# A change to a kernel

A Trainium2 kernel in Tile for eight cores. Each change is traced through the code before it is run; then its result is given, and at the end why.

## The inputs

From the reference program:

~~~python
kernel_name = 'mk_seq_preln_d1_jaxref_r4_6215c9'
~~~

The reference program's inputs, by name, type and shape, before any split over the cores:

~~~text
L0_attn_x: bfloat16 [8, 1024, 256]
L0_attn_in_proj_w: bfloat16 [1024, 256]
L0_attn_conv_w: bfloat16 [512, 512, 4]
L0_attn_conv_b: bfloat16 [512]
L0_attn_dt_w: bfloat16 [512, 512]
L0_attn_dt_b: bfloat16 [512]
L0_attn_A_log: bfloat16 [512, 16]
L0_attn_D: bfloat16 [512]
L0_attn_B_w: bfloat16 [16, 512]
L0_attn_C_w: bfloat16 [16, 512]
L0_attn_out_w: bfloat16 [256, 512]
L0_ffn_gate_w: bfloat16 [8, 256]
L0_ffn_w_gate: bfloat16 [8, 256, 352]
L0_ffn_w_up: bfloat16 [8, 256, 352]
L0_ffn_w_down: bfloat16 [8, 352, 256]
L0_ffn_sw_gate: bfloat16 [256, 352]
L0_ffn_sw_up: bfloat16 [256, 352]
L0_ffn_sw_down: bfloat16 [352, 256]
L0_ffn_shared_gate_w: bfloat16 [1, 256]
~~~

## The kernel

This version passes the check below.

~~~python
from contextlib import ExitStack, nullcontext
from concourse import mybir
from concourse.masks import make_identity
OP = mybir.AluOpType
ACT = mybir.ActivationFunctionType
BF = mybir.dt.bfloat16
F32 = mybir.dt.float32
C8 = ("core_a", "core_b", "hbm")
GROUPS = [list(range(8))]
T, DM, DI, NS = 1024, 256, 512, 16
YS = 3
MANUAL = {mybir.EngineType.Activation, mybir.EngineType.DVE, mybir.EngineType.PE}
SIZES = (384, 384, 256)
STARTS = (0, 384, 768)
NCH = len(SIZES)
LM = max(SIZES)
E, I = 8, 352
ITS = [(0, 128), (128, 128), (256, 96)]
EPS_A, EPS_B = 1.078125, 9.275972843170166e-07
EXPM5 = 0.006737946999085467
def input_shard_spec():
    return {"L0_attn_x": (C8, None, None)}
def kernel(tc, ins, outs):
    nc = tc.nc
    V, S, G, PE, SP = nc.vector, nc.scalar, nc.gpsimd, nc.tensor, nc.sync
    g = {k.split("_", 1)[1]: v for k, v in ins.items()}
    x_d = g["attn_x"]
    with ExitStack() as st:
        const = st.enter_context(tc.sbuf_pool(name="const", bufs=1))
        chk = st.enter_context(tc.sbuf_pool(name="chk", bufs=2))
        ring = st.enter_context(tc.sbuf_pool(name="ring", bufs=4))
        wk = st.enter_context(tc.sbuf_pool(name="wk", bufs=2))
        sm = st.enter_context(tc.sbuf_pool(name="sm", bufs=2))
        ident = const.tile([128, 128], BF, name="ident")
        make_identity(nc, ident[:])
        load_cm = tc.sbuf_pool(name="load", bufs=1)
        load = load_cm.__enter__()
        ps0_cm = tc.psum_pool(name="ps0", bufs=8)
        ps0 = ps0_cm.__enter__()
        def pst(shape, dt=F32):
            return ps0.tile(list(shape), dt, name="ps0_t", tag="ps0_t")
        cw = []
        for a in range(4):
            t = load.tile([128, DI * 4], BF, name=f"cw{a}")
            cw.append(t)
        xs = const.tile([128, 8, DM], BF, name="xs")
        def ld_cw(a):
            SP.dma_start(out=cw[a][:], in_=g["attn_conv_w"][a * 128:(a + 1) * 128, :, :].rearrange("o i k -> o (i k)"))
        ld_cw(0)
        SP.dma_start(out=xs[:], in_=x_d[0, :, :].rearrange("(a p) c -> p a c", p=128))
        ipx = load.tile([128, 4, DM], BF, name="ipx")
        SP.dma_start(out=ipx[:], in_=g["attn_in_proj_w"][0:DI, :].rearrange("(a p) c -> p a c", p=128))
        ld_cw(1)
        small = load.tile([128, 3, 4], BF, name="small")
        with nc.allow_non_contiguous_dma("per-channel vectors"):
            for k, nm in enumerate(("attn_conv_b", "attn_dt_b", "attn_D")):
                SP.dma_start(out=small[:, k, :], in_=g[nm][:].rearrange("(a p) -> p a", p=128))
        ld_cw(2)
        ld_cw(3)
        dtw = load.tile([128, 4, DI], BF, name="dtw")
        SP.dma_start(out=dtw[:], in_=g["attn_dt_w"][:, :].rearrange("(a p) i -> p a i", p=128))
        bcw = load.tile([32, DI], BF, name="bcw")
        SP.dma_start(out=bcw[0:16, :], in_=g["attn_B_w"][:, :])
        SP.dma_start(out=bcw[16:32, :], in_=g["attn_C_w"][:, :])
        alog = load.tile([128, 4, NS], BF, name="alog")
        SP.dma_start(out=alog[:], in_=g["attn_A_log"][:, :].rearrange("(a p) n -> p a n", p=128))
        ipz = load.tile([128, 4, DM], BF, name="ipz")
        SP.dma_start(out=ipz[:], in_=g["attn_in_proj_w"][DI:2 * DI, :].rearrange("(a p) c -> p a c", p=128))
        ow = load.tile([128, 2, DI], BF, name="ow")
        SP.dma_start(out=ow[:], in_=g["attn_out_w"][:, :].rearrange("(a p) i -> p a i", p=128))
        gw = load.tile([9, DM], BF, name="gw")
        SP.dma_start(out=gw[0:8, :], in_=g["ffn_gate_w"][:, :])
        SP.dma_start(out=gw[8:9, :], in_=g["ffn_shared_gate_w"][:, :])
        last_act, manual = [None], [False]
        def act(*args, **kw):
            if manual[0]:
                S.activation(*args, **kw)
                return
            with tc.issue_after(last_act[0]) if last_act[0] is not None else nullcontext():
                i = S.activation(*args, **kw)
            last_act[0] = i.ins if hasattr(i, "ins") else i
        mhalf = const.tile([128, 8], F32, name="mhalf")
        V.memset(mhalf[:], -0.5)
        pre = load.tile([128, 1], F32, name="pre")
        act(pre[:], mhalf[:, 0:1], ACT.Exp)
        zer = const.tile([1, 128], BF, name="zer")
        V.memset(zer[:], 0.0)
        NBM = LM // 64
        duT = [const.tile([65, NBM, 128], BF, name=f"duT{i}") for i in range(6)]
        Bd = [const.tile([65, NBM, NS, 64], BF, name=f"Bd{i}") for i in range(2)]
        eps = load.tile([1, 2, 384], BF, name="eps")
        V.memset(eps[:, 0, :], EPS_A)
        V.memset(eps[:, 1, :], EPS_B)
        xnT = const.tile([128, 2, 3 + T], BF, name="xnT")
        V.memset(xnT[:, :, 0:3], 0.0)
        hl = const.tile([128, 4, NS], BF, name="hl")
        zs = const.tile([128, 4, T], BF, name="zs")
        for i in range(6):
            if i < 2:
                SP.dma_start(out=Bd[i][64:65, :, :, :].rearrange("p a b c -> p (a b c)").rearrange("p (x y) -> p x y", y=384),
                            in_=eps[:, 1, :].unsqueeze(1).to_broadcast([1, 16, 384]))
            SP.dma_start(out=duT[i][64:65, :, :].rearrange("p a c -> p (a c)").rearrange("p (x y) -> p x y", y=384),
                        in_=eps[:, 0, :].unsqueeze(1).to_broadcast([1, 2, 384]))
        def ln_stats(mv, src):
            stt = sm.tile([128, 6], F32, name="stt")
            V.bn_stats(stt[:], src)
            V.bn_aggr(mv, stt[:])
        def ln_rstd(mv, n):
            rs = sm.tile([128, n], F32, name="rs", padded_shape=[128, 4])
            ve = sm.tile([128, n], F32, name="ve", padded_shape=[128, 4])
            V.tensor_scalar(ve[:], mv[:, 0:n, 1], 1e-5, None, OP.add)
            G.tensor_tensor(rs[:], ve[:], mhalf[:, 0:n], OP.pow)
            return rs
        def ln1(lo, hi, pst):
            mv = sm.tile([128, 4, 2], F32, name="mv")
            for tt in range(lo, hi):
                ln_stats(mv[:, tt - lo, :], xs[:, tt, :])
            rs = ln_rstd(mv, hi - lo)
            for tt in range(lo, hi):
                xn = wk.tile([128, DM], BF, name="xn", bufs=3)
                V.tensor_scalar(xn[:], xs[:, tt, :], mv[:, tt - lo, 0:1], rs[:, tt - lo:tt - lo + 1], OP.subtract, OP.mult)
                pt = pst((128, 2, 128), BF)
                for cc_ in range(2):
                    PE.transpose(pt[:, cc_, :], xn[:, cc_ * 128:(cc_ + 1) * 128], ident[:])
                a = tt * 128 + 3
                S.copy(xnT[:, :, a:a + 128], pt[:])
        smf = const.tile([128, 3, 4], F32, name="smf")
        wcv = const.tile([128, 8, DI], BF, name="wcv")
        bcT = const.tile([128, 4, 32], BF, name="bcT")
        dtT = const.tile([128, 4, DI], BF, name="dtT")
        def conv(c, o, u, ps_, later=None):
            t0, L = STARTS[c], SIZES[c]
            pu = ps_((128, L))
            n = 0
            for k in range(4):
                for cc_ in range(2):
                    PE.matmul(pu[:], lhsT=wcv[:, cc_ * 4 + k, o * 128:(o + 1) * 128], rhs=xnT[:, cc_, t0 + k:t0 + k + L],
                              start=(n == 0), stop=(n == 7))
                    n += 1
            def evac():
                S.activation(u[:, o, :], pu[:], ACT.Identity, bias=smf[:, 0, o:o + 1])
            if later is None:
                evac()
            else:
                later(1, evac)
        def new_u(c):
            return chk.tile([128, 4, SIZES[c]], BF, name="u", padded_shape=[128, 4, LM])
        warm = pst((128, 128))
        for _ in range(28):
            PE.matmul(warm[:], lhsT=ident[:], rhs=ident[:], start=True, stop=True)
        u0 = new_u(0)
        for a in range(4):
            cwT = load.tile([128, 4, 4, 128], BF, name="cwT", bufs=2)
            for k in range(4):
                p0 = pst((128, 4, 128), BF)
                for ib in range(4):
                    PE.transpose(p0[:, ib, :], cw[a][:].rearrange("o (i k) -> o i k", k=4)[:, ib * 128:(ib + 1) * 128, k], ident[:])
                (V.tensor_copy if k % 2 else S.copy)(cwT[:, k, :, :], p0[:])
            for c in range(2):
                p1 = pst((128, 4, 128))
                for k in range(4):
                    for ib in range(4):
                        PE.matmul(p1[:, k, :], lhsT=ipx[:, ib, c * 128:(c + 1) * 128], rhs=cwT[:, k, ib, :],
                                  start=(ib == 0), stop=(ib == 3))
                (V.tensor_copy if c else S.copy)(wcv[:, c * 4:c * 4 + 4, a * 128:(a + 1) * 128], p1[:])
            if a == 0:
                ln1(0, 3, pst)
                V.tensor_copy(smf[:], small[:])
            else:
                conv(0, a - 1, u0, pst)
        for ib in range(4):
            p2 = pst((128, DI), BF)
            for a in range(4):
                PE.transpose(p2[:, a * 128:(a + 1) * 128], dtw[:, a, ib * 128:(ib + 1) * 128], ident[:])
            V.tensor_copy(dtT[:, ib, :], p2[:])
        conv(0, 3, u0, pst)
        p5 = pst((128, 4, 32), BF)
        for ib in range(4):
            PE.transpose(p5[:, ib, :], bcw[:, ib * 128:(ib + 1) * 128], ident[0:32, 0:32])
        V.tensor_copy(bcT[:], p5[:])
        hdtb = const.tile([128, 4], F32, name="hdtb")
        V.tensor_scalar(hdtb[:], smf[:, 1, :], 0.5, None, OP.mult)
        An = const.tile([128, 4, NS], F32, name="An")
        act(An[:], alog[:], ACT.Exp)
        mx = load.tile([128, 1], F32, name="mx")
        V.tensor_reduce(mx[:], An[:].rearrange("p a n -> p (a n)"), mybir.AxisListType.X, OP.max)
        big = load.tile([128, 2], BF, name="big")
        V.memset(big[:, 1:2], 1.0)
        V.tensor_scalar(big[:, 0:1], mx[:], 5.0, None, OP.is_gt)
        pf = pst((1, 1))
        PE.matmul(pf[:], lhsT=big[:, 0:1], rhs=big[:, 1:2], start=True, stop=True)
        flag = const.tile([1, 1], mybir.dt.int32, name="flag")
        V.tensor_scalar(flag[:], pf[:], 0.5, None, OP.is_gt)
        clip_on = nc.values_load(flag[0:1, 0:1], engines=(mybir.EngineType.DVE,), min_val=0, max_val=1)
        V.tensor_scalar(An[:], An[:], -1.0, None, OP.mult)
        dD = const.tile([128, 4, 128], BF, name="dD")
        for a in range(4):
            V.tensor_scalar(dD[:, a, :], ident[:], smf[:, 2, a:a + 1], None, OP.mult)
        zT = const.tile([128, 2, DI], BF, name="zT")
        owT = const.tile([128, 4, DM], BF, name="owT")
        gT = const.tile([128, 2, 9], BF, name="gT")
        def late_consts():
            for c in range(2):
                p4 = ps((128, 4, 128), BF)
                for a in range(4):
                    PE.transpose(p4[:, a, :], ipz[:, a, c * 128:(c + 1) * 128], ident[:])
                S.copy(zT[:, c, :], p4[:].rearrange("p a b -> p (a b)"))
            for ib in range(4):
                p4 = ps((128, 2, 128), BF)
                for a in range(2):
                    PE.transpose(p4[:, a, :], ow[:, a, ib * 128:(ib + 1) * 128], ident[:])
                S.copy(owT[:, ib, :], p4[:].rearrange("p a b -> p (a b)"))
            p6 = ps((128, 2, 16), BF)
            for c in range(2):
                PE.transpose(p6[:, c, 0:9], gw[:, c * 128:(c + 1) * 128], ident[0:9, 0:9])
            S.copy(gT[:], p6[:, :, 0:9])
        ps0_cm.__exit__(None, None, None)
        psw = st.enter_context(tc.psum_pool(name="psw", bufs=3, reuse_waits="tile"))
        psb = st.enter_context(tc.psum_pool(name="psb", bufs=2, reuse_waits="tile"))
        psy = st.enter_context(tc.psum_pool(name="psy", bufs=1, reuse_waits="tile"))
        pso = st.enter_context(tc.psum_pool(name="pso", bufs=1, reuse_waits="tile"))
        c_d = nc.dram_tensor("c_scr", [NCH, 16, LM], BF)
        w_d = nc.dram_tensor("w_scr", [NCH, 9, LM], BF)
        def ps(shape, dt=F32):
            return psw.tile(list(shape), dt, name="psm_t", tag="psm_t", bufs=2)
        def psa(shape, dt=F32):
            return psw.tile(list(shape), dt, name="psa_t", tag="psa_t", bufs=1)
        class Steps:
            def __init__(self):
                self.t, self.q = 0, []
            def later(self, lag, fn):
                self.q.append((self.t + lag, fn))
            def tick(self):
                self.t += 1
                due = [f for w, f in self.q if w <= self.t]
                self.q = [(w, f) for w, f in self.q if w > self.t]
                for f in due:
                    f()
        chunks = [dict(Cb={}, dt={}) for _ in range(NCH)]
        def load_c(c, q):
            L = SIZES[c]
            t = chk.tile([128, 4, L], BF, name=f"cb{q}", bufs=1, padded_shape=[128, 4, LM])
            SP.dma_start(out=t[:], in_=c_d[c, q * 4:q * 4 + 4, 0:L].unsqueeze(0).to_broadcast([128, 4, L]))
            chunks[c]["Cb"][q] = t
        def mk_bd(c, n0, nn, eng):
            NB = SIZES[c] // 64
            btk = chunks[c]["btk"]
            eng.tensor_tensor(Bd[c % 2][0:64, 0:NB, n0:n0 + nn, :],
                              btk[:, :, n0:n0 + nn].unsqueeze(3).to_broadcast([64, NB, nn, 64]),
                              ident[0:64, 0:64].unsqueeze(1).unsqueeze(1).to_broadcast([64, NB, nn, 64]), OP.mult)
        def mk_dt(c, o, later, lag=1):
            d, L = chunks[c], SIZES[c]
            NB = L // 64
            u = d["u"]
            pd = psa((128, L))
            for k in range(4):
                PE.matmul(pd[:], lhsT=dtT[:, k, o * 128:(o + 1) * 128], rhs=u[:, k, :], start=(k == 0), stop=(k == 3))
            def tanh():
                th = wk.tile([128, L], F32, name="th", padded_shape=[128, LM])
                S.activation(th[:], pd[:], ACT.Tanh, bias=hdtb[:, o:o + 1], scale=0.5)
                if c == 0 and o == 0:
                    V.tensor_scalar(th[:], th[:], 0.5, 0.5, OP.mult, OP.add)
                else:
                    S.activation(th[:], th[:], ACT.Copy, bias=0.5, scale=0.5)
                def mul():
                    dt = chk.tile([128, L], F32, name="dt", bufs=5, padded_shape=[128, LM])
                    d["dt"][o] = dt
                    V.tensor_scalar(dt[:], th[:], 1e-4, 1.0, OP.max, OP.min)
                    du = wk.tile([128, L], BF, name="du", padded_shape=[128, LM])
                    V.tensor_tensor(du[:], dt[:], u[:, o, :], OP.mult)
                    def tr():
                        pt = psa((64, NB, 128), BF)
                        for tb in range(NB):
                            PE.transpose(pt[:, tb, :], du[:, tb * 64:(tb + 1) * 64], ident[:])
                        later(lag, lambda: S.copy(duT[(c * 4 + o) % 6][0:64, 0:NB, :], pt[:]))
                    later(lag, tr)
                later(2 * lag, mul)
            later(lag, tanh)
        def mk_b(c, later):
            d, L = chunks[c], SIZES[c]
            NB, u = L // 64, d["u"]
            pbt = psa((64, NB, NS))
            for tb in range(NB):
                for k in range(4):
                    PE.matmul(pbt[:, tb, :], lhsT=u[:, k, tb * 64:(tb + 1) * 64], rhs=bcT[:, k, 0:16], start=(k == 0), stop=(k == 3))
            def ev():
                d["btk"] = wk.tile([64, NB, NS], BF, name="btk", padded_shape=[64, NBM, NS])
                V.tensor_copy(d["btk"][:], pbt[:])
            later(1, ev)
        def mk_c(c, later):
            d, L = chunks[c], SIZES[c]
            pb = psa((16, L))
            for k in range(4):
                PE.matmul(pb[:], lhsT=bcT[:, k, 16:32], rhs=d["u"][:, k, :], start=(k == 0), stop=(k == 3))
            def ev():
                bcs = wk.tile([16, L], BF, name="bcs", padded_shape=[16, LM])
                S.copy(bcs[:], pb[:])
                SP.dma_start(out=c_d[c, :, 0:L], in_=bcs[:])
            later(1, ev)
        def now(lag, fn):
            fn()
        def phase_a(c):
            st_ = Steps()
            def go(n):
                for _ in range(n):
                    yield
                    st_.tick()
            chunks[c]["u"] = new_u(c)
            for o in range(4):
                conv(c, o, chunks[c]["u"], psa, st_.later)
                yield from go(2)
            mk_b(c, st_.later)
            yield from go(2)
            mk_c(c, st_.later)
            yield from go(2)
            for i in range(16):
                mk_bd(c, i, 1, G)
                if i % 4 == 0:
                    mk_dt(c, i // 4, st_.later)
                yield from go(2)
            yield from go(4)
        def zgate(lo, hi):
            for o in range(4):
                pz = ps((128, hi - lo))
                for cc_ in range(2):
                    PE.matmul(pz[:], lhsT=zT[:, cc_, o * 128:(o + 1) * 128], rhs=xnT[:, cc_, 3 + lo:3 + hi],
                              start=(cc_ == 0), stop=(cc_ == 1))
                act(zs[:, o, lo:hi], pz[:], ACT.Silu)
        a_t, py_t = {}, {}
        def exps(k):
            c, m = divmod(k, 8)
            if c >= NCH:
                return
            o, q = divmod(m, 2)
            L = SIZES[c]
            a = ring.tile([128, 8, L], BF, name="a", bufs=4, padded_shape=[128, 8, LM])
            for j in range(8):
                act(a[:, j, :], chunks[c]["dt"][o][:], ACT.Exp, scale=An[:, o, q * 8 + j:q * 8 + j + 1])
            a_t[k] = a
        h_t, pb_t = {}, {}
        def emit_b(gi):
            c, i = divmod(gi, 64)
            if c >= NCH:
                return
            o, n = divmod(i, 16)
            L = SIZES[c]
            with tc.high_priority(offset=400):
                pb = psb.tile([128, L], F32, name="pb", padded_shape=[128, 512])
                for tb in range(L // 64):
                    PE.matmul(pb[:, tb * 64:(tb + 1) * 64], lhsT=duT[(c * 4 + o) % 6][:, tb, :], rhs=Bd[c % 2][:, tb, n, :],
                              start=True, stop=True)
            pb_t[gi] = pb
        def scan_one(c, i):
            o, n = divmod(i, 16)
            q = n // 4
            L = SIZES[c]
            if n % 4 == 0:
                h_t[c, o, q] = ring.tile([128, 4, L], BF, name="h", bufs=7, padded_shape=[128, 4, LM])
            h = h_t[c, o, q]
            a = a_t[c * 8 + i // 8]
            if i % 8 == 0:
                with tc.If(clip_on != 0):
                    V.tensor_scalar(a[:], a[:], EXPM5, None, OP.max)
            V.tensor_tensor_scan(h[:, n % 4, :], a[:, n % 8, :], pb_t.pop(c * 64 + i)[:],
                                 0.0 if c == 0 else hl[:, o, n:n + 1], op0=OP.mult, op1=OP.add)
            if n % 4 == 3:
                if c < NCH - 1:
                    G.tensor_copy(hl[:, o, q * 4:q * 4 + 4], h[:, :, L - 1])
                late = o == 3 and q >= 2
                (V if late else G).tensor_tensor(h[:], h[:], chunks[c]["Cb"][q][:], OP.mult)
        def y_group(c, o, q):
            d = chunks[c]
            L = SIZES[c]
            h = h_t.pop((c, o, q))
            if q == 0:
                py_t[0] = psy.tile([128, L], F32, name="py", padded_shape=[128, 512])
                PE.matmul(py_t[0][:], lhsT=dD[:, o, :], rhs=d["u"][:, o, :], start=True, stop=False)
            py = py_t[0]
            for j in range(4):
                PE.matmul(py[:], lhsT=ident[:], rhs=h[:, j, :], start=False, stop=(q == 3 and j == 3))
            if q == 3:
                if o == 0:
                    d["yg"] = chk.tile([128, 4, L], BF, name="yg", bufs=1, padded_shape=[128, 4, LM])
                def ev():
                    V.tensor_tensor(d["yg"][:, o, :], py[:], zs[:, o, STARTS[c]:STARTS[c] + L], OP.mult)
                return ev
        def y_slot(o, q):
            e = o * 16 + q * 4 + 3
            return min(e + 4 * YS, 64 + 2)
        def scan(c, m, m0, rate):
            pa = phase_a(c + 1) if c + 1 < NCH else None
            ys = [(c, o, q) for o in range(4) for q in range(4)]
            evs = []
            acc = 0.0
            for i in range(64):
                gi = c * 64 + i
                for w, ev in list(evs):
                    if w <= i:
                        ev()
                        evs.remove((w, ev))
                if pa is not None and i >= 3:
                    next(pa, None)
                if m is not None and i >= m0:
                    acc += rate(i)
                    while acc >= 1:
                        acc -= 1
                        next(m, None)
                scan_one(c, i)
                emit_b(gi + 2)
                if i % 8 == 7:
                    exps(c * 8 + i // 8 + 4)
                if c + 1 < NCH and i >= 48 and i % 4 == 3:
                    load_c(c + 1, (i - 48) // 4)
                pend = y_pend
                while pend and pend[0][0] <= gi:
                    _, key = pend.pop(0)
                    ev = y_group(*key)
                    if ev:
                        evs.append((i + 2, ev))
                if i % 4 == 3:
                    o, q = i // 16, i % 16 // 4
                    y_pend.append((c * 64 + y_slot(o, q), (c, o, q)))
            if c == NCH - 1:
                while y_pend:
                    ev = y_group(*y_pend.pop(0)[1])
                    if ev:
                        evs.append((0, ev))
                        ev()
                        evs.pop()
            for _, ev in evs:
                ev()
            if pa is not None:
                for _ in pa:
                    pass
            if m is not None:
                for _ in m:
                    pass
        y_pend = []
        def moe(c):
            d = chunks[c]
            L = SIZES[c]
            TT, T0 = L // 128, STARTS[c] // 128
            last = c == NCH - 1
            st_ = Steps()
            later = st_.later
            def go(n=1):
                for _ in range(n):
                    yield
                    st_.tick()
            x1 = bc.tile([128, TT, DM], F32, name="x1", padded_shape=[128, LM // 128, DM])
            x2T = bc.tile([128, 2, L], BF, name="x2T", padded_shape=[128, 2, LM])
            wT = bc.tile([9, L], BF, name="wT", padded_shape=[9, LM])
            mv = sm.tile([128, 4, 2], F32, name="mv")
            for tt in range(TT):
                def oproj(tt=tt):
                    po = ps((128, DM))
                    for k in range(4):
                        PE.matmul(po[:], lhsT=d["yg"][:, k, tt * 128:(tt + 1) * 128], rhs=owT[:, k, :],
                                  start=(k == 0), stop=(k == 3))
                    def add():
                        V.tensor_tensor(x1[:, tt, :], po[:], xs[:, T0 + tt, :], OP.add)
                        ln_stats(mv[:, tt, :], x1[:, tt, :])
                    later(1, add)
                oproj()
                yield from go()
            yield from go()
            rs = ln_rstd(mv, TT)
            yield from go(5)
            for tt in range(TT):
                def norm(tt=tt):
                    x2 = wk.tile([128, DM], BF, name="xn", bufs=3)
                    V.tensor_scalar(x2[:], x1[:, tt, :], mv[:, tt, 0:1], rs[:, tt:tt + 1], OP.subtract, OP.mult)
                    def tr():
                        pt = ps((128, 2, 128), BF)
                        for cc_ in range(2):
                            PE.transpose(pt[:, cc_, :], x2[:, cc_ * 128:(cc_ + 1) * 128], ident[:])
                        later(1, lambda: S.copy(x2T[:, :, tt * 128:(tt + 1) * 128], pt[:]))
                    later(1, tr)
                norm()
                yield from go()
            yield from go(3)
            pl = ps((128, TT, 9))
            for tt in range(TT):
                for cc_ in range(2):
                    PE.matmul(pl[:, tt, :], lhsT=x2T[:, cc_, tt * 128:(tt + 1) * 128], rhs=gT[:, cc_, :],
                              start=(cc_ == 0), stop=(cc_ == 1))
            yield from go()
            lg = sm.tile([128, TT, 9], F32, name="lg", padded_shape=[128, 4, 9])
            V.tensor_copy(lg[:], pl[:])
            m8 = sm.tile([128, TT, 8], F32, name="m8", padded_shape=[128, 4, 8])
            for tt in range(TT):
                V.max(m8[:, tt, :], lg[:, tt, 0:8])
            we = sm.tile([128, TT, 9], F32, name="we", padded_shape=[128, 4, 9])
            V.memset(we[:, :, 8:9], 1.0)
            V.tensor_tensor(we[:, :, 0:8], lg[:, :, 0:8], m8[:, :, 1:2].to_broadcast([128, TT, 8]), OP.is_ge)
            su = sm.tile([128, TT], F32, name="su", padded_shape=[128, 4])
            V.tensor_tensor(su[:], m8[:, :, 0], m8[:, :, 1], OP.add)
            lm = sm.tile([128, TT, 9], F32, name="lm", padded_shape=[128, 4, 9])
            V.tensor_scalar(lm[:, :, 8:9], lg[:, :, 8:9], 0.5, None, OP.mult)
            V.scalar_tensor_tensor(lm[:, :, 0:8], su[:].unsqueeze(2).to_broadcast([128, TT, 8]), -0.5, lg[:, :, 0:8],
                                   OP.mult, OP.add)
            yield from go(2)
            S.activation(lm[:], lm[:], ACT.Tanh)
            yield from go()
            V.tensor_scalar(lm[:], lm[:], 0.5, 0.5, OP.mult, OP.add)
            w9 = sm.tile([128, TT, 9], BF, name="w9", padded_shape=[128, 4, 9])
            V.tensor_tensor(w9[:], lm[:], we[:], OP.mult)
            yield from go()
            pw = ps((9, TT, 128), BF)
            for tt in range(TT):
                PE.transpose(pw[:, tt, :], w9[:, tt, :], ident[:])
            yield from go()
            S.copy(wT[:], pw[:].rearrange("p a b -> p (a b)"))
            if not last:
                SP.dma_start(out=w_d[c, :, 0:L], in_=wT[:])
                wb = bc.tile([128, 9, L], BF, name="wb", padded_shape=[128, 9, LM])
                SP.dma_start(out=wb[:], in_=w_d[c, :, 0:L].unsqueeze(0).to_broadcast([128, 9, L]))
            pos = pso.tile([128, 4, DM], F32, name="pos")
            for i in range((TT + 1) // 2):
                PE.matmul(pos[:, 2 * i:2 * i + 2, :], lhsT=zer[:], rhs=wcv[0:1, 0, :].rearrange("p (a b) -> p a b", a=2),
                          start=True, stop=False, skip_group_check=True)
            d["its"] = True
            yield from go()
            sl, wts, xes = {}, {}, {}
            def weights(e):
                if e >= 9:
                    return
                wg = bc.tile([128, 2, I], BF, name="wg", bufs=3)
                wu = bc.tile([128, 2, I], BF, name="wu", bufs=4)
                wd = bc.tile([128, 3, DM], BF, name="wd", bufs=3)
                sg_, su_, sd_ = ((g["ffn_w_gate"][e, :, :], g["ffn_w_up"][e, :, :], g["ffn_w_down"][e, :, :]) if e < 8 else
                                 (g["ffn_sw_gate"][:, :], g["ffn_sw_up"][:, :], g["ffn_sw_down"][:, :]))
                SP.dma_start(out=wg[:], in_=sg_.rearrange("(c p) i -> p c i", p=128))
                SP.dma_start(out=wu[:], in_=su_.rearrange("(c p) i -> p c i", p=128))
                SP.dma_start(out=wd[:, 0:2, :], in_=sd_[0:256, :].rearrange("(k p) h -> p k h", p=128))
                SP.dma_start(out=wd[0:96, 2, :], in_=sd_[256:352, :])
                wts[e] = (wg, wu, wd)
            def gate(e, it):
                o, sz = ITS[it]
                if it == 0:
                    weights(e)
                pg = ps((128, L))
                for cc_ in range(2):
                    PE.matmul(pg[0:sz, :], lhsT=wts[e][0][:, cc_, o:o + sz], rhs=x2T[:, cc_, :], start=(cc_ == 0), stop=(cc_ == 1))
                def silu():
                    sl[e, it] = bc.tile([128, L], BF, name="sl", bufs=10, padded_shape=[128, LM])
                    act(sl[e, it][0:sz, :], pg[0:sz, :], ACT.Silu)
                later(1, silu)
            def mk_xe(e):
                if e >= 9:
                    return
                xe = bc.tile([128, 2, L], BF, name="xe", bufs=3, padded_shape=[128, 2, LM])
                xes[e] = xe
                if last:
                    pwb = psy.tile([128, L], F32, name="py", padded_shape=[128, 512])
                    PE.matmul(pwb[:], lhsT=ident[0:9, e:e + 1].to_broadcast([9, 128]), rhs=wT[:], start=True, stop=True)
                    later(1, lambda: V.tensor_tensor(xe[:], x2T[:], pwb[:].unsqueeze(1).to_broadcast([128, 2, L]), OP.mult))
                else:
                    (V if e < 3 else G).tensor_tensor(xe[:], x2T[:], wb[:, e, :].unsqueeze(1).to_broadcast([128, 2, L]), OP.mult)
            def ups(e, it):
                wu, wd = wts[e][1:]
                o, sz = ITS[it]
                pu = psb.tile([128, L], F32, name="pb", padded_shape=[128, 512]) if last else ps((128, L))
                for cc_ in range(2):
                    PE.matmul(pu[0:sz, :], lhsT=wu[:, cc_, o:o + sz], rhs=xes[e][:, cc_, :], start=(cc_ == 0), stop=(cc_ == 1))
                def mul():
                    av = bc.tile([128, L], BF, name="av", bufs=3, padded_shape=[128, LM])
                    V.tensor_tensor(av[0:sz, :], sl[e, it][0:sz, :], pu[0:sz, :], OP.mult)
                    def down():
                        for tt in range(TT):
                            PE.matmul(pos[:, tt, :], lhsT=av[0:sz, tt * 128:(tt + 1) * 128], rhs=wd[0:sz, it, :],
                                      start=False, stop=(e == 8 and it == 2), skip_group_check=True)
                    later(1, down)
                later(1, mul)
            if last:
                for e in range(2):
                    for it in range(3):
                        gate(e, it)
                        yield from go()
                for e in range(3):
                    mk_xe(e)
                    yield from go()
                for e in range(9):
                    for it in range(3):
                        ups(e, it)
                        if e + 2 < 9:
                            gate(e + 2, it)
                        yield from go()
                    yield from go()
                    mk_xe(e + 3)
            else:
                for e0 in range(0, 9, 3):
                    for e in range(e0, e0 + 3):
                        for it in range(3):
                            gate(e, it)
                            yield from go()
                    yield from go()
                    if e0 == 0:
                        for e in range(3):
                            mk_xe(e)
                            yield from go()
                    for e in range(e0, e0 + 3):
                        for it in range(3):
                            ups(e, it)
                            yield from go()
                        if it == 2:
                            mk_xe(e + 3)
                    yield from go(2)
            yield from go(3)
            fin = bc.tile([128, TT, DM], BF, name="fin", padded_shape=[128, LM // 128, DM])
            d["fin"] = fin
            for tt in range(TT):
                V.tensor_tensor(fin[:, tt, :], pos[:, tt, :], x1[:, tt, :], OP.add)
        def send(c):
            TT = SIZES[c] // 128
            for i0 in range(0, TT, 2):
                ix = range(i0, min(TT, i0 + 2))
                got = [bc.tile([128, 8, DM], BF, name="got", bufs=2) for _ in ix]
                with tc.collective(replica_groups=GROUPS, shared_outs=[t_[:] for t_ in got], sems=len(got)) as cc:
                    ks = [cc.remote_dma_broadcast_einops(t_[:], chunks[c]["fin"][:, i, :], remote_sem=sem, repeat="R p f -> S p R f")
                          for t_, i, sem in zip(got, ix, cc.sems)]
                    for t_, k, sem in zip(got, ks, cc.sems):
                        cc.wait_inc(sem, k, acquire=[t_[:]])
                for t_, i in zip(got, ix):
                    t0 = STARTS[c] + i * 128
                    SP.dma_start(out=outs[0][:, t0:t0 + 128, :].rearrange("r p f -> p r f"), in_=t_[:])
        chunks[0]["u"] = u0
        mk_dt(0, 0, now)
        mk_b(0, now)
        mk_bd(0, 0, 2, V)
        mk_bd(0, 2, 2, V)
        mk_c(0, now)
        for q in range(4):
            load_c(0, q)
        mk_bd(0, 4, 4, V)
        mk_bd(0, 8, 4, G)
        mk_bd(0, 12, 4, G)
        exps(0)
        mk_dt(0, 1, now)
        late_consts()
        ln1(3, 6, ps)
        ln1(6, 8, ps)
        exps(1)
        mk_dt(0, 2, now)
        mk_dt(0, 3, now)
        exps(2)
        load_cm.__exit__(None, None, None)
        bc = st.enter_context(tc.sbuf_pool(name="bc", bufs=1, reuse_waits="tile"))
        zgate(0, 512)
        zgate(512, 1024)
        exps(3)
        manual[0] = True
        with tc.manual_schedule(engines=MANUAL):
            emit_b(0)
            emit_b(1)
            scan(0, None, 0, None)
            for c in range(1, NCH):
                d = chunks[c - 1]
                scan(c, moe(c - 1), 5, lambda i: 2.6 if "its" in d else 1.2)
                send(c - 1)
            for _ in moe(NCH - 1):
                pass
        send(NCH - 1)
~~~

## The check

Each version is built for the chip and then run in the instruction-level simulator with its race detector on. The run must end, and the outputs must be finite and agree with the reference within bounds. A version can fail by a data race, a semaphore race, a deadlock, NaN or inf, wrong values, a read of memory that it has not written, or a refusal by the build. The simulator fills memory that was never written with NaN and refuses most reads of bytes that still belong to an earlier tile. Tile gives a tile its slot at its first write; tiles of one tag take their slots in the order in which the code first writes them, while other ready work may be reordered; a deadlock over slots is found when the kernel is built. The race detector takes semaphore waits and drains, with what follows from them, as order. Queue order serves between TensorE's matmuls and transposes, except in the row-tile case below; on another engine it does not order a compute instruction's write after an earlier compute instruction's read, whatever the distance. It also counts as data races, when nothing orders them, two engines on one PSUM bank and 32-partition quadrant, reads included; two matmuls from different row tiles of one tiling mode into one bank and quadrant; and two Pool instructions in which different Q7 cores both read or both write the same 16 partitions, the cores being counted from each operand's start partition. A wait on an engine's compute instruction covers its earlier compute instructions. Most reads of SBUF or PSUM bytes last written under another tensor's name are refused, padding included.

## Change 1, to the kernel above

~~~diff
--- before.py
+++ after.py
@@ -128,21 +128,22 @@
         wcv = const.tile([128, 8, DI], BF, name="wcv")
         bcT = const.tile([128, 4, 32], BF, name="bcT")
         dtT = const.tile([128, 4, DI], BF, name="dtT")
-        def conv(c, o, u, ps_, later=None):
+        def conv(c, o, u, ps_):
+            for _ in conv_steps(c, o, u, ps_, 8, now):
+                pass
+        def now(lag, fn):
+            fn()
+        def conv_steps(c, o, u, ps_, per, later):
             t0, L = STARTS[c], SIZES[c]
             pu = ps_((128, L))
-            n = 0
-            for k in range(4):
-                for cc_ in range(2):
-                    PE.matmul(pu[:], lhsT=wcv[:, cc_ * 4 + k, o * 128:(o + 1) * 128], rhs=xnT[:, cc_, t0 + k:t0 + k + L],
-                              start=(n == 0), stop=(n == 7))
-                    n += 1
-            def evac():
-                S.activation(u[:, o, :], pu[:], ACT.Identity, bias=smf[:, 0, o:o + 1])
-            if later is None:
-                evac()
-            else:
-                later(1, evac)
+            for n in range(8):
+                k, cc_ = n // 2, n % 2
+                PE.matmul(pu[:], lhsT=wcv[:, cc_ * 4 + k, o * 128:(o + 1) * 128], rhs=xnT[:, cc_, t0 + k:t0 + k + L],
+                          start=(n == 0), stop=(n == 7))
+                if n % per == per - 1 and n < 7:
+                    yield
+            later(1, lambda: S.activation(u[:, o, :], pu[:], ACT.Identity, bias=smf[:, 0, o:o + 1]))
+            yield
         def new_u(c):
             return chk.tile([128, 4, SIZES[c]], BF, name="u", padded_shape=[128, 4, LM])
         warm = pst((128, 128))
@@ -166,6 +167,8 @@
             if a == 0:
                 ln1(0, 3, pst)
                 V.tensor_copy(smf[:], small[:])
+                ln1(3, 6, pst)
+                ln1(6, 8, pst)
             else:
                 conv(0, a - 1, u0, pst)
         for ib in range(4):
@@ -199,21 +202,6 @@
         zT = const.tile([128, 2, DI], BF, name="zT")
         owT = const.tile([128, 4, DM], BF, name="owT")
         gT = const.tile([128, 2, 9], BF, name="gT")
-        def late_consts():
-            for c in range(2):
-                p4 = ps((128, 4, 128), BF)
-                for a in range(4):
-                    PE.transpose(p4[:, a, :], ipz[:, a, c * 128:(c + 1) * 128], ident[:])
-                S.copy(zT[:, c, :], p4[:].rearrange("p a b -> p (a b)"))
-            for ib in range(4):
-                p4 = ps((128, 2, 128), BF)
-                for a in range(2):
-                    PE.transpose(p4[:, a, :], ow[:, a, ib * 128:(ib + 1) * 128], ident[:])
-                S.copy(owT[:, ib, :], p4[:].rearrange("p a b -> p (a b)"))
-            p6 = ps((128, 2, 16), BF)
-            for c in range(2):
-                PE.transpose(p6[:, c, 0:9], gw[:, c * 128:(c + 1) * 128], ident[0:9, 0:9])
-            S.copy(gT[:], p6[:, :, 0:9])
         ps0_cm.__exit__(None, None, None)
         psw = st.enter_context(tc.psum_pool(name="psw", bufs=3, reuse_waits="tile"))
         psb = st.enter_context(tc.psum_pool(name="psb", bufs=2, reuse_waits="tile"))
@@ -297,46 +285,83 @@
                 S.copy(bcs[:], pb[:])
                 SP.dma_start(out=c_d[c, :, 0:L], in_=bcs[:])
             later(1, ev)
-        def now(lag, fn):
-            fn()
         def phase_a(c):
-            st_ = Steps()
-            def go(n):
-                for _ in range(n):
-                    yield
-                    st_.tick()
             chunks[c]["u"] = new_u(c)
             for o in range(4):
-                conv(c, o, chunks[c]["u"], psa, st_.later)
-                yield from go(2)
-            mk_b(c, st_.later)
-            yield from go(2)
-            mk_c(c, st_.later)
-            yield from go(2)
+                yield from conv_steps(c, o, chunks[c]["u"], psa, 3, later)
+                yield
+            mk_b(c, later)
+            yield
+            yield
+            mk_c(c, later)
+            yield
+            yield
             for i in range(16):
                 mk_bd(c, i, 1, G)
                 if i % 4 == 0:
-                    mk_dt(c, i // 4, st_.later)
-                yield from go(2)
-            yield from go(4)
-        def zgate(lo, hi):
-            for o in range(4):
-                pz = ps((128, hi - lo))
-                for cc_ in range(2):
-                    PE.matmul(pz[:], lhsT=zT[:, cc_, o * 128:(o + 1) * 128], rhs=xnT[:, cc_, 3 + lo:3 + hi],
-                              start=(cc_ == 0), stop=(cc_ == 1))
-                act(zs[:, o, lo:hi], pz[:], ACT.Silu)
-        a_t, py_t = {}, {}
-        def exps(k):
-            c, m = divmod(k, 8)
+                    mk_dt(c, i // 4, later)
+                yield
+        def startup_rest():
+            for c in range(2):
+                def f(c=c):
+                    p4 = ps((128, 4, 128), BF)
+                    for a in range(4):
+                        PE.transpose(p4[:, a, :], ipz[:, a, c * 128:(c + 1) * 128], ident[:])
+                    later(1, lambda: S.copy(zT[:, c, :], p4[:].rearrange("p a b -> p (a b)")))
+                f()
+                yield
+            mk_dt(0, 2, later)
+            for ib in range(0, 4, 2):
+                def f(ib=ib):
+                    p4 = ps((128, 2, 2, 128), BF)
+                    for i in range(2):
+                        for a in range(2):
+                            PE.transpose(p4[:, i, a, :], ow[:, a, (ib + i) * 128:(ib + i + 1) * 128], ident[:])
+                    later(1, lambda: S.copy(owT[:, ib:ib + 2, :], p4[:].rearrange("p i a b -> p i (a b)")))
+                f()
+                yield
+            def f():
+                p6 = ps((128, 2, 16), BF)
+                for c in range(2):
+                    PE.transpose(p6[:, c, 0:9], gw[:, c * 128:(c + 1) * 128], ident[0:9, 0:9])
+                later(1, lambda: S.copy(gT[:], p6[:, :, 0:9]))
+            f()
+            yield
+            yield
+            mk_dt(0, 3, later)
+            yield
+            yield
+            yield
+            yield
+            burst[0] = True
+            for lo in (0, 512):
+                for o in range(4):
+                    def f(o=o, lo=lo):
+                        pz = ps((128, 512))
+                        for cc_ in range(2):
+                            PE.matmul(pz[:], lhsT=zT[:, cc_, o * 128:(o + 1) * 128], rhs=xnT[:, cc_, 3 + lo:3 + lo + 512],
+                                      start=(cc_ == 0), stop=(cc_ == 1))
+                        later(1, lambda: act(zs[:, o, lo:lo + 512], pz[:], ACT.Silu))
+                    f()
+                    if o % 2:
+                        yield
+            yield
+            burst[0] = False
+            load_cm.__exit__(None, None, None)
+            bcp.append(st.enter_context(tc.sbuf_pool(name="bc", bufs=1, reuse_waits="tile")))
+            yield from phase_a(1)
+        a_t, py_t, burst, n_exp, bcp = {}, {}, [False], [0], []
+        def exp_one():
+            c, i = divmod(n_exp[0], 64)
             if c >= NCH:
                 return
-            o, q = divmod(m, 2)
+            o, n = divmod(i, 16)
             L = SIZES[c]
-            a = ring.tile([128, 8, L], BF, name="a", bufs=4, padded_shape=[128, 8, LM])
-            for j in range(8):
-                act(a[:, j, :], chunks[c]["dt"][o][:], ACT.Exp, scale=An[:, o, q * 8 + j:q * 8 + j + 1])
-            a_t[k] = a
+            k = n_exp[0] // 8
+            if i % 8 == 0:
+                a_t[k] = ring.tile([128, 8, L], BF, name="a", bufs=4, padded_shape=[128, 8, LM])
+            act(a_t[k][:, n % 8, :], chunks[c]["dt"][o][:], ACT.Exp, scale=An[:, o, n:n + 1])
+            n_exp[0] += 1
         h_t, pb_t = {}, {}
         def emit_b(gi):
             c, i = divmod(gi, 64)
@@ -368,85 +393,59 @@
                     G.tensor_copy(hl[:, o, q * 4:q * 4 + 4], h[:, :, L - 1])
                 late = o == 3 and q >= 2
                 (V if late else G).tensor_tensor(h[:], h[:], chunks[c]["Cb"][q][:], OP.mult)
-        def y_group(c, o, q):
+        def y_mm(c, o, n):
             d = chunks[c]
             L = SIZES[c]
-            h = h_t.pop((c, o, q))
-            if q == 0:
+            h = h_t[c, o, n // 4]
+            if n == 0:
                 py_t[0] = psy.tile([128, L], F32, name="py", padded_shape=[128, 512])
                 PE.matmul(py_t[0][:], lhsT=dD[:, o, :], rhs=d["u"][:, o, :], start=True, stop=False)
             py = py_t[0]
-            for j in range(4):
-                PE.matmul(py[:], lhsT=ident[:], rhs=h[:, j, :], start=False, stop=(q == 3 and j == 3))
-            if q == 3:
+            PE.matmul(py[:], lhsT=ident[:], rhs=h[:, n % 4, :], start=False, stop=(n == 15))
+            if n == 15:
                 if o == 0:
                     d["yg"] = chk.tile([128, 4, L], BF, name="yg", bufs=1, padded_shape=[128, 4, LM])
-                def ev():
-                    V.tensor_tensor(d["yg"][:, o, :], py[:], zs[:, o, STARTS[c]:STARTS[c] + L], OP.mult)
-                return ev
-        def y_slot(o, q):
-            e = o * 16 + q * 4 + 3
-            return min(e + 4 * YS, 64 + 2)
-        def scan(c, m, m0, rate):
-            pa = phase_a(c + 1) if c + 1 < NCH else None
-            ys = [(c, o, q) for o in range(4) for q in range(4)]
-            evs = []
-            acc = 0.0
+                later(2, lambda: V.tensor_tensor(d["yg"][:, o, :], py[:], zs[:, o, STARTS[c]:STARTS[c] + L], OP.mult))
+        y_at = {}
+        for c in range(NCH):
+            for o in range(4):
+                for n in range(16):
+                    e = o * 16 + n // 4 * 4 + 3
+                    w = {48: 60, 52: 63, 56: 64, 60: 65}.get(e - 3, e + 4 * YS - 3 + n % 4)
+                    y_at.setdefault(c * 64 + w, []).append((c, o, n))
+        main = Steps()
+        later = main.later
+        def scan(c, pa, m, m0):
             for i in range(64):
                 gi = c * 64 + i
-                for w, ev in list(evs):
-                    if w <= i:
-                        ev()
-                        evs.remove((w, ev))
-                if pa is not None and i >= 3:
+                main.tick()
+                if pa is not None:
                     next(pa, None)
                 if m is not None and i >= m0:
-                    acc += rate(i)
-                    while acc >= 1:
-                        acc -= 1
-                        next(m, None)
+                    next(m, None)
+                for key in y_at.pop(gi, ()):
+                    y_mm(*key)
+                cnt = 0
+                while not burst[0] and cnt < 2 and n_exp[0] < 8 * (gi // 8 + 4):
+                    exp_one()
+                    cnt += 1
                 scan_one(c, i)
                 emit_b(gi + 2)
-                if i % 8 == 7:
-                    exps(c * 8 + i // 8 + 4)
                 if c + 1 < NCH and i >= 48 and i % 4 == 3:
                     load_c(c + 1, (i - 48) // 4)
-                pend = y_pend
-                while pend and pend[0][0] <= gi:
-                    _, key = pend.pop(0)
-                    ev = y_group(*key)
-                    if ev:
-                        evs.append((i + 2, ev))
-                if i % 4 == 3:
-                    o, q = i // 16, i % 16 // 4
-                    y_pend.append((c * 64 + y_slot(o, q), (c, o, q)))
-            if c == NCH - 1:
-                while y_pend:
-                    ev = y_group(*y_pend.pop(0)[1])
-                    if ev:
-                        evs.append((0, ev))
-                        ev()
-                        evs.pop()
-            for _, ev in evs:
-                ev()
-            if pa is not None:
-                for _ in pa:
-                    pass
-            if m is not None:
-                for _ in m:
-                    pass
-        y_pend = []
+            for g_ in (pa, m):
+                if g_ is not None:
+                    for _ in g_:
+                        main.tick()
         def moe(c):
             d = chunks[c]
             L = SIZES[c]
             TT, T0 = L // 128, STARTS[c] // 128
             last = c == NCH - 1
-            st_ = Steps()
-            later = st_.later
+            bc = bcp[0]
             def go(n=1):
                 for _ in range(n):
                     yield
-                    st_.tick()
             x1 = bc.tile([128, TT, DM], F32, name="x1", padded_shape=[128, LM // 128, DM])
             x2T = bc.tile([128, 2, L], BF, name="x2T", padded_shape=[128, 2, LM])
             wT = bc.tile([9, L], BF, name="wT", padded_shape=[9, LM])
@@ -465,7 +464,7 @@
                 yield from go()
             yield from go()
             rs = ln_rstd(mv, TT)
-            yield from go(5)
+            yield from go(6)
             for tt in range(TT):
                 def norm(tt=tt):
                     x2 = wk.tile([128, DM], BF, name="xn", bufs=3)
@@ -519,7 +518,6 @@
             for i in range((TT + 1) // 2):
                 PE.matmul(pos[:, 2 * i:2 * i + 2, :], lhsT=zer[:], rhs=wcv[0:1, 0, :].rearrange("p (a b) -> p a b", a=2),
                           start=True, stop=False, skip_group_check=True)
-            d["its"] = True
             yield from go()
             sl, wts, xes = {}, {}, {}
             def weights(e):
@@ -590,22 +588,25 @@
                     mk_xe(e + 3)
             else:
                 for e0 in range(0, 9, 3):
-                    for e in range(e0, e0 + 3):
-                        for it in range(3):
-                            gate(e, it)
+                    lst = [(e, it) for e in range(e0, e0 + 3) for it in range(3)]
+                    burst[0] = True
+                    for i, (e, it) in enumerate(lst):
+                        gate(e, it)
+                        if i % 2 or i == 8:
                             yield from go()
                     yield from go()
+                    burst[0] = False
                     if e0 == 0:
+                        yield from go(3)
                         for e in range(3):
                             mk_xe(e)
                             yield from go()
-                    for e in range(e0, e0 + 3):
-                        for it in range(3):
-                            ups(e, it)
-                            yield from go()
+                    for i, (e, it) in enumerate(lst):
+                        ups(e, it)
                         if it == 2:
                             mk_xe(e + 3)
-                    yield from go(2)
+                        if i % 2 or i == 8:
+                            yield from go()
             yield from go(3)
             fin = bc.tile([128, TT, DM], BF, name="fin", padded_shape=[128, LM // 128, DM])
             d["fin"] = fin
@@ -615,7 +616,7 @@
             TT = SIZES[c] // 128
             for i0 in range(0, TT, 2):
                 ix = range(i0, min(TT, i0 + 2))
-                got = [bc.tile([128, 8, DM], BF, name="got", bufs=2) for _ in ix]
+                got = [bcp[0].tile([128, 8, DM], BF, name="got", bufs=2) for _ in ix]
                 with tc.collective(replica_groups=GROUPS, shared_outs=[t_[:] for t_ in got], sems=len(got)) as cc:
                     ks = [cc.remote_dma_broadcast_einops(t_[:], chunks[c]["fin"][:, i, :], remote_sem=sem, repeat="R p f -> S p R f")
                           for t_, i, sem in zip(got, ix, cc.sems)]
@@ -635,29 +636,22 @@
         mk_bd(0, 4, 4, V)
         mk_bd(0, 8, 4, G)
         mk_bd(0, 12, 4, G)
-        exps(0)
+        for _ in range(8):
+            exp_one()
         mk_dt(0, 1, now)
-        late_consts()
-        ln1(3, 6, ps)
-        ln1(6, 8, ps)
-        exps(1)
-        mk_dt(0, 2, now)
-        mk_dt(0, 3, now)
-        exps(2)
-        load_cm.__exit__(None, None, None)
-        bc = st.enter_context(tc.sbuf_pool(name="bc", bufs=1, reuse_waits="tile"))
-        zgate(0, 512)
-        zgate(512, 1024)
-        exps(3)
         manual[0] = True
         with tc.manual_schedule(engines=MANUAL):
             emit_b(0)
             emit_b(1)
-            scan(0, None, 0, None)
+            scan(0, startup_rest(), None, 0)
             for c in range(1, NCH):
-                d = chunks[c - 1]
-                scan(c, moe(c - 1), 5, lambda i: 2.6 if "its" in d else 1.2)
+                scan(c, phase_a(c + 1) if c + 1 < NCH else None, moe(c - 1), 4)
                 send(c - 1)
+            for w in sorted(y_at):
+                for key in y_at[w]:
+                    y_mm(*key)
+            main.tick()
+            main.tick()
             for _ in moe(NCH - 1):
-                pass
+                main.tick()
         send(NCH - 1)
~~~

### Trace

1. Hunks, in order.
 - `conv` becomes a wrapper over the generator `conv_steps` (PSUM tag `psa_t` or `ps0_t`, tile `u`).
 - `ln1(3, 6)` and `ln1(6, 8)` move into the start-up, on `ps0`.
 - `late_consts` goes; its work moves to `startup_rest`, which also takes `mk_dt(0,2)`, `mk_dt(0,3)`, the z gate, the close of `load`, the opening of `bc`, and `phase_a(1)`.
 - `exps` becomes `exp_one`, two per slot (ring `a`, 4 slots).
 - `y_group` becomes `y_mm`, timed by `y_at` (tag `py`, 1 slot).
 - One `Steps` object, `main`, serves all; `moe` steps once per slot, with `burst` pausing the exps and two gates or ups per step (`psm_t`, 2 slots).
 - The tail drains `y_at` and ticks twice.

2. Names. `conv` calls `now`, which is bound before the first call. `later`, `burst`, `bcp` and `n_exp` are bound before `startup_rest`, `phase_a` or `moe` is advanced. Lambdas inside `f` close over defaults or locals of `f`, so no loop variable leaks. With `per=8`, `n % 8 == 7` and `n < 7` never hold together, so `conv` issues all eight matmuls and evacuates at once.

3. Start-up in `scan(0)`. Slots i=0,1 build `zT`; i=2 runs `mk_dt(0,2)` and `owT`; i=3 the rest of `owT`; i=4 `gT`; i=6 `mk_dt(0,3)`; i=10 to 13 the eight z gates; i=15 closes `load` and starts `phase_a(1)`. The last readers of `ipz`, `ow` and `gw` are at i=4, before the close. `mk_dt` lags are tanh +1, `mul` +3, `tr` +4, copy +5, so dt(0,2) exists at i=5 and dt(0,3) at i=9. `zs` is written by i=14 and first read at i=29.

4. Is an exp ever issued before its `dt`, or a scan before its exp? Eight exps precede the scan; with two per slot the count is 28 after i=9. The burst holds it to i=14; it is 32 after i=16, 48 after i=24, 64 after i=35. Exp 32 comes at i=17, after dt(0,2). The `If` at i=24 reads rows 24 to 31, complete since i=16; at i=32 the count is past 40. Exp 64 needs `n_exp < 8 * (gi // 8 + 4)`, so i=40.

5. `phase_a(1)` from i=15: each conv takes four slots (15-18, 19-22, 23-26, 27-30), the last evacuation at i=30. `mk_b` is at 31, its `btk` at 32, `mk_c` at 33, the first `mk_bd` and `mk_dt(1,0)` at 35, dt(1,0) at 38. Exp 64 at i=40 finds it. `mk_bd` row 15 is at i=50, the copy of the last `duT` at 52; `emit_b(64)` is at i=62. No unwritten operand there.

6. Bursts in `scan(1)`. `moe(0)` starts at i=4: `ln_rstd` at 8, norms 14 to 16, `pl` at 20, `pos` at 26, first burst 27 to 32, `mk_xe` 36 to 38, ups 39 to 43, second burst 44 to 49, third 55 to 60. The exp count is 96 at i=3, 112 at i=19, 118 at i=26, 128 at 37, 136 at 43, 144 at 53, 150 at 63. Scan gi=96 needs 104, gi=120 needs 128, gi=128 needs 136. All are met.

7. Ring slots. Tile k of `a` takes the slot of k-4. At gi the largest k is gi//8+3, so the old tile belongs to octet gi//8-1, already scanned. `dt` has five: dt(2,3), written at `scan(1)` i=35, replaces dt(1,2), read by exps 96 to 111, issued by i=19. dt(2,2) at i=31 replaces dt(1,1), read up to exp 95 at i=3. `duT[4]` is rewritten at i=33, its last chunk-1 reader issued at i=13; `duT[5]` at i=37, last reader at i=29.

8. Could `psa_t`, one slot, close a cycle? `mk_dt` now comes every four slots, so at i=39 the tick issues `tr` (the transposes into `pt`) and the same slot then issues the next `pd` matmul, whose slot is freed only by the copy at i=40. TensorE therefore stands at `pd` until ScalarE reaches that copy. Ahead of it on ScalarE are exps issued by i=35, which wait for scans of a finished octet, and those need `pb` tiles issued before `pd`. In the tick at i=40 the copy was queued before the new tanh. The wait points forward but meets nothing that waits for TensorE after `pd`. At `scan(1)` i=28 the gates follow `pd` on TensorE, and their silus come after the copy in tick 29.

9. The same question for `py`. Column o=0 ends at i=27 and its product is queued with lag 2, for i=29; o=1 starts a new `py` at i=28 by `start=True`. TensorE waits there for a VectorE instruction issued one slot later. Before it on VectorE stands scan 28, whose `pb` came at i=26 and whose exp and `h` slot are older. Lag-1 work queued at 28 follows the product in the queue. i=44 and i=60 behave likewise, and because the new group waits for that read, no bank conflict arises.

10. `h` and the tail of y. Group g starts at 4g and its matmuls run at 4g+12 to 4g+15; slot reuse by group g+7 is at 4g+28. Late groups map to 60, 63, 64, 65, and o=2 ends at 59, so `py` columns never interleave. The last product is at i=3 of the next chunk, `moe` reads `yg` from i=4. After chunk 2, keys 192 and 193 are drained and two ticks run the lag-2 product before `moe(2)`.

11. `psm_t`, two slots: each step issues at most two gates or ups, and the following tick issues both readers before new tiles. `sl` needs nine of ten per batch; batch two overwrites idx 0's tile at tick 45, read at tick 40. `av` has three: at tick 41 `down` 0 and 1 precede `mul` 3. `fin` follows the final ups by four steps, `down` by two.

12. Split conv groups keep one `start` and one `stop` in a bank of their own; other TensorE work between them goes to other banks. The Trainium skill's PSUM page confines a start's clearing to that bank and its written quadrants, so sums survive.

13. The earlier `ln1` calls use `xs`, loaded at the start, and `pst` tiles freed by `S.copy`. How the builder treats a pool closed inside a manual region is not printed; nothing shown forbids it.

14. Forecast: no fault found. The riskiest new access is the `py` start at i=28, one slot before the product that frees it; the in-order `main.tick()` at i=29, with only scan 28 ahead, closes it. A pass is expected, the remaining doubt being a slot cycle at build.

Verdict before the run: it passes the check (chance of passing: 79 in 100).

### Result

The version deadlocked.

~~~text
concourse.bass_interp.DeadlockException: Deadlock detected!
Tile wd_3552 (needed by I-3555, InstDMACopy from kernel.py::533) is waiting for a slot of tag 'wd' (without tag= or offset=, a tile's tag is its name) of pool 'bc' (bufs=3); all of that tag's slots are held by wd_2949, wd_2985, wd_3030.
Tile wg_3844 (needed by I-3847, InstDMACopy from kernel.py::531) is waiting for a slot of tag 'wg' (without tag= or offset=, a tile's tag is its name) of pool 'bc' (bufs=3); all of that tag's slots are held by wg_3550, wg_3579, wg_3621.
Tile wu_3845 (needed by I-3848, InstDMACopy from kernel.py::532) is waiting for a slot of tag 'wu' (without tag= or offset=, a tile's tag is its name) of pool 'bc' (bufs=4); all of that tag's slots are held by wu_3029, wu_3551, wu_3580, wu_3622.
Tile av_3169 (needed by I-3170, InstTensorTensor from kernel.py::566) is waiting for a slot of tag 'av' (without tag= or offset=, a tile's tag is its name) of pool 'bc' (bufs=3); all of that tag's slots are held by av_3129, av_3131, av_3167.
Tile psm_t_3158 (needed by I-3159, InstMatmult from kernel.py::563) is waiting for a slot of tag 'psm_t' (without tag= or offset=, a tile's tag is its name) of pool 'psw' (bufs=2); all of that tag's slots are held by psm_t_3136, psm_t_3155.
Tile a_3325 (needed by I-3326, InstActivation from kernel.py::77) is waiting for a slot of tag 'a' (without tag= or offset=, a tile's tag is its name) of pool 'ring' (bufs=4); all of that tag's slots are held by a_2575, a_2820, a_3094, a_3235.
If the tiles on a line above must be live at the same time, raise bufs= for their tag or give some of them another tag.
Core 0, ins I-3160, InstMatmult from kernel.py::563 deadlocked waiting for instruction I-3159, InstMatmult from kernel.py::563 to start in instruction I-3160
Core 0, ins I-3161, InstMatmult from kernel.py::569 deadlocked waiting for instruction I-3160, InstMatmult from kernel.py::563 to start in instruction I-3161
[cut]
~~~

## Trying a fix

The printed part, which ends in a cut, shows a cycle: I-3159 (`ups`) needs `psm_t_3158`, whose two slots are held by `psm_t_3136` and `psm_t_3155`; `mul` I-3170 needs `av_3169`; `down` I-3161 stands behind I-3160 on TensorE. In the last slot of `scan(1)`, `m` likely issued the pair ending in `psm_t_3136`. The drain's `for _ in g_:` then calls `next(m)` before any `main.tick()`, so another pair (3155, 3158) precedes the downs that free `av_3129`, and the mul that reads 3136. Mul waits for down, down for ups, ups for mul. The change's shared-`main` drain sets it off. A repair is to tick before the first drained step, as every slot does. The final `moe` loop already has ticks before it.

~~~diff
--- before.py
+++ after.py
@@ -434,4 +434,5 @@
                 if c + 1 < NCH and i >= 48 and i % 4 == 3:
                     load_c(c + 1, (i - 48) // 4)
+            main.tick()
             for g_ in (pa, m):
                 if g_ is not None:
~~~

The new tick issues the downs and muls of the last slot before the drain's first pair, so at most two `psm_t` tiles are unread and `av_3129` is freed ahead. An exhausted `pa` adds no tick between. The tick also advances lagged work at the end of chunks 0 and 2; no y product is then pending, since column 3 ends two slots later. A second slot cycle or a race behind this deadlock remains the risk, so a pass is likely, not sure. Chance of passing: 83 in 100.

The patched version passed the check.

The pass confirms that the missing tick was the fault and that nothing behind it fails the check; the patched version was not run on a chip. The patch cures the fault: at the ends of `scan(1)` and `scan(2)` it restores the order of the slots. At the end of `scan(0)` the tick is not needed: no lagged work is pending there, so it advances none, against what was written before the run, and it does no harm. The pairing, the bursts and the shared `main` all stay, and no other place needs mending.

## Why change 1 failed

The deciding rule, from the message and the code, is that a slot's release must neither be queued behind an instruction that waits for that slot nor need an instruction that is. Here the `mul` that releases `psm_t_3136` is on VectorE, but it needs an `av` slot whose `down` is queued on TensorE behind the waiting `ups`. The first kernel was protected by `st_.tick()` inside `go`, which ran at every resumption of `moe`, in the slot loop and in the drain alike.

On a chip. The build stops while the instructions are being ordered, so no program exists and nothing reaches a chip.

The trace in hindsight. Step 11 failed: "each step issues at most two gates or ups, and the following tick issues both readers before new tiles". It took for granted that a tick separates every two steps of `moe`. That holds inside the loop, where `main.tick()` opens each slot, but not at the exit, where the drain's first resumption has no tick before it.

Step 6 stopped at "third 55 to 60". Three more steps give pairs of `ups` at i=61, 62 and 63, with three `ups` left for the drain; the printed `for _ in g_:` with its `main.tick()` then shows four `ups` in a row against two `psm_t` slots. Step 11's `av` check, "at tick 41 `down` 0 and 1 precede `mul` 3", is right for a step inside the slot loop; the drain was not traced.

Step 2 checked only names, closures and the `per=8` case, and no step compared the removed `st_.tick()` with its replacement. Step 13's doubt about closing a pool inside the manual region played no part: the patched version passed with that pool closed there.

To carry over. When a generator's own tick is moved to its driver, check the driver's loop exit: count ticks between the last in-loop resumption and the first drain resumption. With the steps issued there, recount each tag's slots and ask whether the releasing instruction, or anything it waits for, is queued behind the one that waits.
